# A change to a kernel

A Trainium2 kernel in raw Bass. Each change is traced through the code before it is run; then its result is given, and at the end why.

## The inputs

From the reference program:

~~~python
kernel_name = 'mk_adaln_attn_ffn_d1_seqx_r8_28af5c'
~~~

The reference program's inputs, by name, type and shape:

~~~text
x: float32 [16, 128, 128]
cond_1024: float32 [16, 128]
L0_cond_gate_w: float32 [384, 4]
L0_cond_gate_b: float32 [4]
L0_cond_time_w: float32 [128, 8]
L0_cond_time_b: float32 [8]
L0_cond_ew1: float32 [4, 128, 512]
L0_cond_eb1: float32 [4, 512]
L0_cond_ew2: float32 [4, 512, 128]
L0_cond_eb2: float32 [4, 128]
L0_cond_sw1: float32 [128, 512]
L0_cond_sb1: float32 [512]
L0_cond_sw2: float32 [512, 128]
L0_cond_sb2: float32 [128]
L0_attn_in_proj_w: float32 [772, 128]
L0_attn_conv_w: float32 [512, 4]
L0_attn_conv_b: float32 [512]
L0_attn_dt_bias: float32 [4]
L0_attn_A_log: float32 [4]
L0_attn_D: float32 [4]
L0_attn_norm_w: float32 [256]
L0_attn_out_proj_w: float32 [128, 256]
L0_cond2_weight_matrix: float32 [256, 128]
L0_cond2_W_proj: float32 [128, 128]
L0_cond2_b_proj: float32 [128]
L0_ffn_w1: float32 [512, 128]
L0_ffn_b1: float32 [512]
L0_ffn_w2: float32 [128, 512]
L0_ffn_b2: float32 [128]
~~~

## The kernel

This version passes the check below. Parts that the changes do not touch are left out, as marked.

~~~python
import concourse.bass as bass
from concourse import mybir
from contextlib import ExitStack
import math
class Order:
    def __init__(self, eng, sem):
        self.eng, self.sem, self.count = eng, sem, 0
    def step(self, ins):
        self.count += 1
        ins.then_inc(self.sem, 1)
        return self.count
    def wait(self, mark=None):
        self.eng.wait_ge(self.sem, self.count if mark is None else mark)
    def link(self, ins):
        self.step(ins)
        self.wait()
def build(nc, x, cond, gate_w, gate_b, time_w, time_b, ew1, eb1, ew2, eb2, sw1, sb1, sw2, sb2,
# ... lines 18 to 21 left out
    f16 = mybir.dt.float16
# ... lines 23 to 25 left out
    P = 128
    B, L, DM = x.shape
    E = gate_w.shape[1]
    H = sw1.shape[1]
    HC = H // P
# ... lines 31 to 33 left out
    HD = DI // NH
    CD = conv_w.shape[0]
    JC = CD // P
    KW = conv_w.shape[1]
    F = f_w1.shape[0]
    FC = F // P
    GB = 4
    NG = B // GB
    GT = GB * L
    GP = GB // 2
    L3 = L // 3
    EPS = 1e-5
    MAGIC = 1.5 * 2.0 ** 23
    K = 2
# ... lines 48 to 53 stand in the diff
        def sb(name, shape, dt=f32):
            return ctx.enter_context(nc.sbuf_tensor(name, shape, dt))
        def sem(name):
            return ctx.enter_context(nc.semaphore(name))
        bank = [ctx.enter_context(nc.psum_tensor(f"bank{i}", [P, 512], f32)) for i in range(8)]
        dA_dram = nc.dram_tensor("dA_dram", [NG - 1, GR * L], f32).ap()
        x_tok = sb("x_tok", [P, B, DM])
        x_hi = sb("x_hi", [P, B * L], f16)
        x_lo = sb("x_lo", [P, B * L], f16)
        c_hi = sb("c_hi", [P, B * L], f16)
        c_lo = sb("c_lo", [P, B * L], f16)
        c_grp = sb("c_grp", [P, GB, DM])
        res = sb("res", [P, B, DM])
        up_nat = sb("up_nat", [P, E + 1, H])
        up_hi = sb("up_hi", [P, (E + 1) * H], f16)
        up_lo = sb("up_lo", [P, (E + 1) * H], f16)
        down = sb("down", [P, (E + 1) * HC * DM])
        eb1_rows = sb("eb1_rows", [E * HC, P])
        eb1_cols = sb("eb1_cols", [P, E, HC])
        NR = 64 + E + 1
        b2_rows = sb("b2_rows", [NR, DM])
        b2_first = sb("b2_first", [NR, DM], f16)
        b2_parts = sb("b2_parts", [NR, DM], f16)
        C_SB1 = 0
        C_CB = C_SB1 + HC
# ... lines 79 to 94 left out
        in_hi = sb("in_hi", [P, TAP0 + KW * BC], f16)
        in_lo = sb("in_lo", [P, TAP0 + KW * BC], f16)
# ... lines 97 to 124 left out
        mask_rows = sb("mask_rows", [P, NR])
        mask_T = sb("mask_T", [NR, P])
# ... lines 127 to 130 left out
        gmax = sb("gmax", [P, B])
        gsum = sb("gsum", [P, B])
        gtop = sb("gtop", [P, B])
        rank = sb("rank", [P, B, E])
        numbers = sb("numbers", [1, B, K, E])
        first_col = sb("first_col", [1, B * K])
        offset = sb("offset", [1, B * K], mybir.dt.int32)
        pick = sb("pick", [P, B, K, E])
        w_all = sb("w_all", [P, B, E + 1])
        w_slot = sb("w_slot", [P, B, K])
        w_row = sb("w_row", [NR, B])
        w_first = sb("w_first", [NR, B], f16)
# ... lines 143 to 149 stand in the diff
        dt_all = sb("dt_all", [P, B, NH])
        dA_all = sb("dA_all", [P, GR])
        dA_row = sb("dA_row", [GR, L])
        dA_bc = sb("dA_bc", [P, GB, NH * L])
        z_act = sb("z_act", [P, JI, GT])
        xD = sb("xD", [P, JI, GT])
        xbc = sb("xbc", [P, JC, GT])
        g_sb = sb("g_sb", [P, GT])
        x_dt = sb("x_dt", [P, GB, DI])
        mixer = sb("mixer", [P, GB, NH * L])
        y_g = sb("y_g", [P, JI, GT])
        mod = y_g[:, 0, 0:128].rearrange("p (b n) -> p b n", n=2 * E)
        gate_sum, gl, shift, prob, w_tok = (y_g[:, 0, 128 + 64 * n:192 + 64 * n].rearrange("p (b e) -> p b e", e=E) for n in range(5))
        w_pick = y_g[:, 1, 0:128].rearrange("p (b k e) -> p b k e", k=K, e=E)
        w_own = y_g[0:NR, 1, 128:208].rearrange("p (b e) -> p b e", e=E + 1)
# ... lines 165 to 167 left out
        bias_prod = mixer[:, 3, 0:GB * K * HC * E].rearrange("p (u c e) -> p u c e", c=HC, e=E)
        y_sq = sb("y_sq", [P, JI, GT])
# ... lines 170 to 172 left out
        r_T = sb("r_T", [P, GT])
# ... lines 174 to 194 left out
        wmean_127 = sb("wmean_127", [P, 2])
        e_grp = sb("e_grp", [P, GB, DM])
        e_sq = sb("e_sq", [P, GT])
        q1_f = sb("q1_f", [P, GT])
        q1 = sb("q1", [P, GT], bf16)
        q1_T = sb("q1_T", [P, GT], bf16)
        h_sq = sb("h_sq", [P, F])
        q2 = sb("q2", [P, GB, F], bf16)
        q2_T = sb("q2_T", [P, GB, F], bf16)
        y_out = sb("y_out", [P, GB, DM])
        names = """proj_in cond_in shared_in down_s_in downs_in bias_in in_in ffn_in gate_in mix_in rows_in eb1_in
            dA_out dA_in out_sent v_order p_order ident_ready idle_ready consts
# ... lines 207 to 213 stand in the diff
            xr_psum x_tap_ready x_conv_ready x_ready bc_psum bc_ready z_psum z_ready xD_ready xs_T_psum x_dt_ready g_psum g_copied scan_done mix_ready
            y_psum y_g_ready y_sq_ready y_sum_ready ss_psum ms_ready yr_ready out_proj_psum r_grp_ready res_b2_ready
            rT_psum rT_ready e_psum e_ready ssq1 rr1 q1_ready q1T_psum q1T_ready h_psum h_pre_ready h_act_ready
            ssq2 rr2 q2_f_ready q2_ready q2T_psum q2T_ready o_psum y_out_ready""".split()
        s = {n: sem(n) for n in names}
        experts_in = [sem(f"experts_in{n}") for n in range(E // 2)]
        x_in = [sem(f"x_in{g}") for g in range(NG)]
        EB1, MASK, LOGIT = 64, 128, 256
        X_BANK = (7, 4, 5, 6)
        ROWS = 4
        LAST = NG - 1
        def col(c, n=1):
            return cols[:, c:c + n]
        IN_PARTS = ((slice(0, X0), bank[7][:, 0:X0]), (slice(X0, TAP0), bank[6][:, DI:2 * DI]),
                    (slice(TAP0, TAP0 + 2 * BC), bank[4][:, :]), (slice(TAP0 + 2 * BC, TAP0 + 4 * BC), bank[5][:, :]))
# ... lines 229 to 236 left out
        def shared_bank(g, c):
            return bank[c % 2] if g else bank[(0, 1, 2, 7)[c]]
# ... lines 239 to 242 left out
        def span(p=None):
            return slice(0, GB) if p is None else slice(2 * p, 2 * p + 2)
        def over(p=None, n=DM):
            return slice(0, GB * n) if p is None else slice(2 * p * n, (2 * p + 2) * n)
        def pair_cols(p):
            return slice(p * 2 * L, (p + 1) * 2 * L)
        block = ctx.enter_context(nc.Block())
        @block.sync
        def _(sp):
# ... lines 252 to 254 left out
            sp.dma_start(up_nat[:, E, :], sw1).then_inc(s["shared_in"], 16)
            small = ((sb1.rearrange("(c p) -> c p", p=P), C_SB1),
# ... lines 257 to 261 left out
            for lo in range(0, E, 2):
                sp.dma_start(up_nat[:, lo:lo + 2, :], ew1[lo:lo + 2, :, :].rearrange("e d h -> d e h"))\
                    .then_inc(experts_in[lo // 2], 16)
            sp.dma_start(down[:, E * H:].rearrange("p (c d) -> p c d", d=DM),
                         sw2.rearrange("(c p) d -> p c d", p=P)).then_inc(s["down_s_in"], 16)
            sp.dma_start(down[:, 0:E * H].rearrange("p (c d) -> p c d", d=DM),
                         ew2.rearrange("e (c p) d -> p (e c) d", p=P)).then_inc(s["downs_in"], 16)
            for lo in (0, 32, 64):
                for dst, src in ((b2_rows[lo:lo + E, :], eb2),
                                 (b2_rows[lo + E:lo + E + 1, :], sb2.rearrange("(c p) -> c p", p=P))):
# ... lines 272 to 307 left out
        def _(pool):
# ... lines 309 to 329 left out
            for e in range(E):
                order.step(pool.memset(number[:, e:e + 1], float(e * H)))
            order.step(pool.memset(w_all[:, :, :], 1.0))
            for rows_of in (mask_rows, b2_parts, select, uw_rows):
# ... lines 334 to 337 left out
            for lo in (0, 32, 64):
                order.step(pool.tensor_copy(mask_rows[:, lo:lo + E + 1], mask[:, :]))
            for lo in (0, 32, 64):
                order.link(pool.tensor_copy(select[lo:lo + B, :], ident[lo:lo + B, lo:lo + B]))
# ... lines 342 to 345 left out
            order.step(pool.tensor_tensor(third_w[:, 0:2, :], gate_w_sb[:, 0:1, :].broadcast_to([P, 2, E]), gate_w_sb[:, 1:3, :], ALU.add))
            order.wait()
            pool.tensor_tensor(third_w[:, 2, :], third_w[:, 0, :], gate_w_sb[:, 2, :], ALU.add).then_inc(s["third_w_ready"], 1)
            order.step(pool.tensor_copy(identb[:, :], ident[:, :]))
            for h in range(NH):
                order.step(pool.tensor_copy(ident4[:, h, :], ident[:, :]))
            order.wait()
            pool.sem_inc(s["consts"], 1)
            def bias_weights(g):
                if g:
                    pool.wait_ge(s["down_s_done"], g)
                pool.tensor_tensor(w_mask_T[:, :, :],
# ... lines 358 to 363 stand in the diff
                pool.tensor_tensor(grp(res, g), c_grp[:, :, :].rearrange("p b d -> p (b d)"), grp(x_tok, g), ALU.add)\
                    .then_inc(s["res_ready"], 1)
            def times_tap(k):
                pool.tensor_tensor(in_tap[k], in_nat[:, 2 * JI:, :],
                                   conv_w_sb[:, JI:, k:k + 1].broadcast_to([P, JC - JI, DM]), ALU.mult)\
                    .then_inc(s["in_tap_ready"], 1)
            def round_weights():
                pool.wait_ge(s["wmean_ready"], 1)
                for k, (nat, q) in enumerate(((w1_nat[:, :, :].rearrange("p c d -> p (c d)"),
                                               w1_q[:, :, :].rearrange("p c d -> p (c d)")),
                                              (w2_nat[:, :], w2_q[:, :]))):
                    order.link(pool.tensor_scalar(wtmp[:, k, :], nat, wscale[:, k:k + 1], MAGIC, ALU.mult, ALU.add))
                    order.link(pool.tensor_scalar(wtmp[:, k, :], wtmp[:, k, :], MAGIC, 1.0, ALU.subtract, ALU.min))
                    pool.tensor_scalar(q, wtmp[:, k, :], -1.0, None, ALU.max).then_inc(s["w_q_ready"], 1)
            def times_D(g):
# ... lines 379 to 384 left out
                pool.tensor_tensor(xD[:, :, :], xbc[:, 0:JI, :], D_col[:, :].unsqueeze(2).broadcast_to([P, JI, GT]),
                                   ALU.mult).then_inc(s["xD_ready"], 1)
            def norm_power(g, p=None):
                pool.wait_ge(s["ms_ready"], done(g, p))
                pool.tensor_tensor(y_r[:, span(p)], y_ms[:, span(p)], minus_half[:, span(p)], ALU.pow)\
                    .then_inc(s["yr_ready"], 1)
            def add_b2(g):
                pool.wait_ge(s["r_grp_ready"], (g + 1) * GB)
                pool.tensor_tensor(res[:, g * GB:(g + 1) * GB, :], r_grp[:, :, :],
                                   b2_sb[:, :].unsqueeze(1).broadcast_to([P, GB, DM]), ALU.add)\
                    .then_inc(s["res_b2_ready"], 1)
            def quant_power(g, k, p=None):
                pool.wait_ge(s[f"ssq{k + 1}"], g * GB + batches(p).stop)
                order.link(pool.tensor_scalar(ms[:, g % 2, k, span(p)], ssq[:, g % 2, k, span(p)], EPS * (DM, F)[k], None,
                                              ALU.add))
# ... lines 400 to 405 stand in the diff
            order.link(pool.tensor_tensor(b2_parts[64:NR, :], b2_rows[64:NR, :], b2_first[64:NR, :], ALU.subtract))
            pool.wait_ge(s["w_T_ready"], 1)
            bias_weights(0)
            pool.wait_ge(s["up_lo_ready"], E + 1)
            pool.wait_ge(s["in_in"], 16 * 7)
            for k in range(KW):
                times_tap(k)
            round_weights()
            pool.wait_ge(s["out_ready"], 1)
            for j in range(JI):
# ... lines 416 to 421 stand in the diff
                if g == LAST:
                    break
                bias_weights(g + 1)
                times_D(g)
                if g:
                    quant_power(g - 1, 1)
                norm_power(g)
                add_b2(g)
            f, m = LAST - 1, LAST
            norm_power(m, 0)
            norm_power(m, 1)
            quant_power(m, 0, 0)
# ... lines 434 to 439 left out
        def _(act):
# ... lines 441 to 446 left out
            def x_first(g):
                act.wait_ge(s["thirds_ready"], g + 1)
                act.activation(x_hi[:, g * GT:(g + 1) * GT], bank[X_BANK[g]][:, :], ACT.Copy, scale=XS)\
                    .then_inc(s["x_hi_ready"], 1)
            def up_first(e):
                act.activation(up_hi[:, e * H:(e + 1) * H], up_nat[:, e, :], ACT.Copy, scale=WS)\
# ... lines 453 to 455 left out
            act.activation(cond_silu[:, :], col(C_COND, B), ACT.Silu).then_inc(s["silu_ready"], 1)
            act.preload_act_table_set("exp_and_others")
            act.wait_ge(s["mod_psum"], 1)
            both = bank[1][:, 0:2 * E * B].rearrange("p (b n) -> p b n", n=2 * E)
            act.activation(mod[:, :, 0:E], both[:, :, 0:E], ACT.Copy, bias=1.0).then_inc(s["mod_ready"], 1)
            act.copy(mod[:, :, E:], both[:, :, E:]).then_inc(s["mod_ready"], 1)
            act.wait_ge(s["shared_in"], 16)
            up_first(E)
            for e in range(E):
                act.wait_ge(experts_in[e // 2], 16)
                up_first(e)
            act.wait_ge(s["gl_ready"], 1)
            act.activation(prob[:, :, :], shift[:, :, :], ACT.Exp).then_inc(s["prob_exp"], 1)
            def shared_gelu(g, c):
# ... lines 470 to 479 stand in the diff
                    act.wait_ge(s["slot_bias_ready"], g + 1)
                if g * U + u >= 4:
                    act.wait_ge(s["down_done"], g * U + u - 3)
                b, k = g * GB + u // K, u % K
                for c in range(HC):
                    at = slice(c * L, (c + 1) * L)
                    ins = act.activation(hid[:, u % 4, at], bank[u % 2][:, at], ACT.Gelu_apprx_tanh,
                                         bias=slot_bias[:, b, k, c:c + 1], scale=1.0 / (XS * WS))
                ins.then_inc(s["gelu_done"], 1)
            def copy_shared(g):
                act.wait_ge(s["down_s_done"], g + 1)
# ... lines 491 to 497 stand in the diff
                               scale=CS).then_inc(s["c_hi_ready"], 1)
            def in_first(n):
                at, src = IN_PARTS[n]
                act.wait_ge(s["in_psum"], n + 1)
                act.activation(in_hi[:, at], src, ACT.Copy, scale=IS).then_inc(s["in_hi_ready"], 1)
            def magnitudes():
                act.wait_ge(s["ffn_in"], 64)
                act.activation(wabs[:, 0, :], w1_nat[:, :, :].rearrange("p c d -> p (c d)"), ACT.Abs,
                               accum_out=wsum[:, 0:1]).then_inc(s["abs_done"], 1)
                act.activation(wabs[:, 1, :], w2_nat[:, :], ACT.Abs, accum_out=wsum[:, 1:2])\
                    .then_inc(s["abs_done"], 1)
            def copy_weights_T():
                for k, dst in enumerate((w1_qT[:, :], w2_qT[:, :, :].rearrange("p c d -> p (c d)"))):
                    act.wait_ge(s["w_qT_psum"], k + 1)
                    act.copy(dst, bank[6 + k][:, 0:256].bitcast(bf16)).then_inc(s["w_qT_ready"], 1)
            def step_exp(g):
# ... lines 514 to 517 left out
                act.activation(dt_t[1][:, :], dt_t[0][:, :], ACT.Exp, scale=-1.0).then_inc(s["dt_exp"], 1)
# ... lines 519 to 521 left out
            def decay_exp(g):
                act.wait_ge(s["dt_mul"], g + 1)
                act.activation(dA_all[:, :], dt_t[0][:, :], ACT.Exp, scale=-1.0).then_inc(s["dt_exp"], 1)
            def last_tap(g, j):
# ... lines 526 to 529 left out
                act.activation(xbc[:, j, :], bank[4 + j][:, :], ACT.Copy, scale=conv_w_sb[:, j, KW - 1:KW])\
                    .then_inc(s["x_tap_ready"], 1)
            def silu_x(g, j):
                act.wait_ge(s["x_conv_ready"], g * XC + j + 1)
                act.activation(xbc[:, j, :], xbc[:, j, :], ACT.Silu, bias=col(C_CB + j),
                               scale=1.0 / (CS * IS)).then_inc(s["x_ready"], 1)
            def silu_bc(g, n):
# ... lines 537 to 539 left out
                act.activation(xbc[:, JI + n, :], bank[n][:, :], ACT.Silu, bias=col(C_CB + JI + n),
                               scale=1.0 / (CS * IS)).then_inc(s["bc_ready"], 1)
            def silu_z(g, j):
# ... lines 543 to 545 left out
                act.activation(z_act[:, j, :], bank[j][:, :], ACT.Silu, scale=1.0 / (CS * IS)).then_inc(s["z_ready"], 1)
            def copy_g(g):
# ... lines 548 to 550 left out
                act.copy(g_sb[:, :], bank[0 if g == LAST else 2][:, :]).then_inc(s["g_copied"], 1)
# ... lines 552 to 556 left out
            def copy_r_T(g, p=None):
# ... lines 558 to 561 left out
                act.copy(r_T[:, over(p, L)], src).then_inc(s["rT_ready"], 1)
            def copy_e(g, p=None):
# ... lines 564 to 567 left out
                act.copy(e_grp[:, span(p), :].rearrange("p b d -> p (b d)"), src).then_inc(s["e_ready"], 1)
# ... lines 569 to 574 left out
            def copy_q1_T(g, p=None):
# ... lines 576 to 578 left out
                if p is None:
                    act.copy(q1_T[:, :], bank[7][:, 0:GT // 2].bitcast(bf16)).then_inc(s["q1T_ready"], 1)
                else:
                    act.activation(q1_T[:, over(p, L)], bank[p][:, 0:2 * L], ACT.Copy, bias=-MAGIC)\
# ... lines 583 to 589 left out
                    act.wait_ge(s["ssq2"], g * GB + b)
                act.activation(h_sq[:, :], h_of(g)[:, b, :], ACT.Square,
                               accum_out=ssq[:, g % 2, 1, b:b + 1]).then_inc(s["ssq2"], 1)
            def copy_q2_T(g, b):
                act.wait_ge(s["q2T_psum"], g * GB + b + 1)
                if g:
                    act.wait_ge(s["o_psum"], g)
                act.activation(q2_T[:, b, :], ffn_bank(g, b)[:, :], ACT.Copy, bias=-MAGIC).then_inc(s["q2T_ready"], 1)
            def condition():
                act.wait_ge(s["u_psum"], 1)
                act.activation(u_T[:, :], bank[6][:, 0:B], ACT.Gelu, bias=col(C_PB)).then_inc(s["u_ready"], 1)
            for c in range(HC):
# ... lines 602 to 607 stand in the diff
            in_first(1)
            copy_shared(0)
            slot_gelu(0, 2)
# ... lines 611 to 616 stand in the diff
            slot_gelu(0, 6)
            slot_gelu(0, 7)
            shared_gelu(1, 0)
            first_parts(0, 0)
            shared_gelu(1, 1)
# ... lines 622 to 627 stand in the diff
                step_log(g)
                decay_exp(g)
                last_tap(g, 0)
                last_tap(g, 1)
                silu_bc(g, 0)
                silu_bc(g, 1)
                if f >= 0:
                    copy_q1_T(f)
                silu_z(g, 0)
                silu_x(g, 0)
                silu_z(g, 1)
                silu_x(g, 1)
# ... lines 640 to 642 left out
                elif g < LAST:
# ... lines 644 to 661 left out
                if f < 0:
                    copy_weights_T()
                slot_gelu(e, U - 1)
                first_parts(e, 0)
                copy_r_T(g)
                if e < LAST:
                    shared_gelu(e + 1, 0)
                copy_e(g)
                squares_1(g)
                if e < LAST:
                    shared_gelu(e + 1, 1)
                first_parts(e, 1)
# ... lines 674 to 679 stand in the diff
            squares(m, 1)
            gelu(f, 0)
            gelu(f, 1)
            copy_r_T(m, 0)
            copy_r_T(m, 1)
            copy_e(m, 0)
            squares_1(m, 0)
            copy_e(m, 1)
            squares_1(m, 1)
            gelu(f, 2)
            gelu(f, 3)
            squares_2(f, 0)
# ... lines 692 to 706 left out
        def _(dve):
            order = Order(dve, s["v_order"])
            v, link = nc.vector, order.link
            def exact_parts(whole, rest, parts, n):
                for k in range(3):
                    link(v.tensor_copy(parts[0:n, k, :], whole))
                    if k < 2:
                        link(v.tensor_tensor(rest[0:n, k, :], whole, parts[0:n, k, :], ALU.subtract))
                        whole = rest[0:n, k, :]
            def x_second(g):
                dve.wait_ge(s["x_hi_ready"], g + 1)
                at = slice(g * GT, (g + 1) * GT)
                v.scalar_tensor_tensor(out=x_lo[:, at], in0=bank[X_BANK[g]][:, :], scalar=XS, in1=x_hi[:, at],
                                       op0=ALU.mult, op1=ALU.subtract).then_inc(s["x_lo_ready"], 1)
            def up_second(e):
                dve.wait_ge(s["up_hi_ready"], 1 if e == E else e + 2)
                v.scalar_tensor_tensor(out=up_lo[:, e * H:(e + 1) * H], in0=up_nat[:, e, :], scalar=WS,
                                       in1=up_hi[:, e * H:(e + 1) * H], op0=ALU.mult, op1=ALU.subtract)\
                    .then_inc(s["up_lo_ready"], 1)
# ... lines 726 to 736 left out
            v.tensor_copy(col(C_COND, B), bank[3][:, C_COND:C_END]).then_inc(s["cols_ready"], 1)
# ... lines 738 to 757 left out
            v.tensor_tensor(shift[:, :, :], gl[:, :, :], gmax[:, :].unsqueeze(2).broadcast_to([P, B, E]), ALU.subtract)                .then_inc(s["gl_ready"], 1)
            dve.wait_ge(s["consts"], 1)
            link(v.tensor_tensor(gt[:, :, :, :], gl[:, :, :].unsqueeze(2).broadcast_to([P, B, E, E]),
                                 gl[:, :, :].unsqueeze(3).broadcast_to([P, B, E, E]), ALU.subtract))
# ... lines 762 to 769 left out
            v.tensor_scalar(offset[:, :], first_col[:, :], float((E - 1) * H), None, ALU.min).then_inc(s["offset_ready"], 1)
# ... lines 771 to 774 left out
            order.step(v.tensor_copy(eb1_cols[:, :, :].rearrange("p e c -> p (e c)"), bank[3][:, EB1:EB1 + E * HC]))
            order.step(v.tensor_copy(mask_T[:, :], bank[3][0:NR, MASK:MASK + P]))
# ... lines 777 to 779 left out
            def slot_biases(g):
                at = slice(g * GB, (g + 1) * GB)
                link(v.tensor_tensor(bias_prod[:, :, :, :],
                                     pick[:, at, :, :].rearrange("p b k e -> p (b k) e").unsqueeze(2).broadcast_to([P, GB * K, HC, E]),
                                     eb1_cols[:, :, :].rearrange("p e c -> p c e").unsqueeze(1).broadcast_to([P, GB * K, HC, E]),
                                     ALU.mult))
                link(v.tensor_reduce(slot_bias[:, at, :, :].rearrange("p b k c -> p (b k) c"), bias_prod[:, :, :, :], AX.X, ALU.add))
                dve.sem_inc(s["slot_bias_ready"], 1)
            slot_biases(0)
            dve.wait_ge(s["prob_exp"], 1)
            order.step(v.scalar_tensor_tensor(out=w_all[:, :, 0:E], in0=rank[:, :, :], scalar=float(K), in1=prob[:, :, :],
                                              op0=ALU.is_lt, op1=ALU.mult))
            link(v.tensor_reduce(gsum[:, :], prob[:, :, :], AX.X, ALU.add))
            link(v.tensor_reduce(gtop[:, :], w_all[:, :, 0:E], AX.X, ALU.add))
            link(v.scalar_tensor_tensor(out=gtop[:, :], in0=gsum[:, :], scalar=1e-8, in1=gtop[:, :], op0=ALU.mult, op1=ALU.add))
            link(v.reciprocal(gtop[:, :], gtop[:, :]))
# ... lines 796 to 801 stand in the diff
            order.wait()
            link(v.tensor_tensor(w_T[32:64, :], w_row[32:64, :], w_first[32:64, :], ALU.subtract))
            dve.sem_inc(s["w_T_ready"], 1)
            for g in range(1, NG):
                x_second(g)
            link(v.tensor_tensor(w_tok[:, :, :], w_all[:, :, 0:E], mask[:, 0:E].unsqueeze(1).broadcast_to([P, B, E]), ALU.mult))
            link(v.tensor_tensor(w_pick[:, :, :, :], pick[:, :, :, :], w_tok[:, :, :].unsqueeze(2).broadcast_to([P, B, K, E]),
                                 ALU.mult))
            w_slot_at = order.step(v.tensor_reduce(w_slot[:, :, :].rearrange("p b k -> p (b k)"),
                                                   w_pick[:, :, :, :].rearrange("p b k e -> p (b k) e"), AX.X, ALU.add))
            for g in range(1, NG):
                slot_biases(g)
            def add_slots(g, p):
                dve.wait_ge(s["y_s_copied"], g + 1)
                dve.wait_ge(s["down_done"], g * U + 4 * p + 4)
# ... lines 817 to 819 left out
                for k in range(K):
                    for b in range(2):
                        if k:
                            order.wait(first[b])
                        ins = v.scalar_tensor_tensor(out=c_grp[:, 2 * p + b, :], in0=at[:, b, k, :],
                                                     scalar=w_slot[:, g * GB + 2 * p + b, k:k + 1],
                                                     in1=c_grp[:, 2 * p + b, :], op0=ALU.mult, op1=ALU.add)
                        if k:
                            ins.then_inc(s["y_added"], 1)
                        else:
                            first.append(order.step(ins))
            def second_parts(g, p):
                dve.wait_ge(s["c_hi_ready"], g * GP + p + 1)
                at = slice(g * GT + 2 * p * L, g * GT + (2 * p + 2) * L)
                v.scalar_tensor_tensor(out=c_lo[:, at], in0=bank[2 + p][:, 0:2 * L], scalar=CS,
                                       in1=c_hi[:, at], op0=ALU.mult, op1=ALU.subtract)\
                    .then_inc(s["c_lo_ready"], 1)
            def in_second(n):
                at, src = IN_PARTS[n]
                dve.wait_ge(s["in_hi_ready"], n + 1)
                v.scalar_tensor_tensor(out=in_lo[:, at], in0=src, scalar=IS, in1=in_hi[:, at],
                                       op0=ALU.mult, op1=ALU.subtract).then_inc(s["in_ready"], 1)
            def out_weights():
                dve.wait_ge(s["in_psum"], 2)
                for j in range(JI):
                    order.step(v.tensor_scalar(out_T[:, j, :], bank[6][:, j * P:(j + 1) * P], col(C_NW + j), None, ALU.mult))
                for h in range(NH):
                    lo = h % 2 * HD
                    order.step(v.tensor_copy(D_col[lo:lo + HD, h // 2:h // 2 + 1], D_all[lo:lo + HD, h:h + 1]))
# ... lines 849 to 866 left out
            def step_sizes(g):
# ... lines 868 to 875 left out
                v.scalar_tensor_tensor(out=dt_t[0][:, :], in0=dts, scalar=2.0, in1=dt_raw[:, :],
                                       op0=ALU.mult, op1=ALU.subtract).then_inc(s["dt_in"], 1)
            def step_sums(g):
# ... lines 879 to 881 left out
                link(v.scalar_tensor_tensor(out=dt_t[1][:, :], in0=dt_t[2][:, :], scalar=1.0, in1=dt_t[1][:, :],
                                            op0=ALU.subtract, op1=ALU.subtract))
            def step_decays(g):
                dts = steps(g)
                dve.wait_ge(s["dt_ln"], g + 1)
                link(v.tensor_tensor(dt_t[3][:, :], dt_t[3][:, :], dt_t[1][:, :], ALU.subtract))
# ... lines 888 to 965 left out
            def add_residual(g, p=None):
                dve.wait_ge(s["out_proj_psum"], done(g, p))
                dve.wait_ge(s["yr_ready"], done(g, p))
                dve.wait_ge(s["res_ready"], g + 1)
# ... lines 970 to 1001 left out
            def round_1(g, p=None):
# ... lines 1003 to 1008 left out
                if not as_f32(g, 0):
# ... lines 1010 to 1012 left out
                    ins = v.tensor_scalar(q1[:, over(p)], q1_f[:, over(p)], MAGIC, None, ALU.subtract)
# ... lines 1014 to 1029 left out
            def whole_2(g, b):
# ... lines 1031 to 1033 left out
                v.tensor_scalar(q2[:, b, :], h_of(g)[:, b, :], MAGIC, None, ALU.subtract).then_inc(s["q2_ready"], 1)
            def copy_q2_T(g, b):
# ... lines 1036 to 1038 left out
                if as_f32(g, 1):
                    v.tensor_scalar(q2_T[:, b, :], ffn_bank(g, b)[:, :], MAGIC, None, ALU.subtract)\
# ... lines 1041 to 1043 left out
            def output(g, p=None):
                dve.wait_ge(s["o_psum"], done(g, p))
                dve.wait_ge(s["res_b2_ready"], g + 1)
                if g:
                    dve.wait_ge(s["out_sent"], g * 16)
                for b in batches(p):
                    at = slice(b * DM, (b + 1) * DM) if p is None else slice(b % 2 * DM, (b % 2 + 1) * DM)
                    ins = v.scalar_tensor_tensor(out=y_out[:, b, :], in0=bank[7 if p is None else 6 + p][:, at],
                                                 scalar=qk[:, g % 2, 1, b:b + 1], in1=res[:, g * GB + b, :],
                                                 op0=ALU.mult, op1=ALU.add)
                ins.then_inc(s["y_out_ready"], 1)
            in_second(0)
            in_second(1)
            out_weights()
# ... lines 1058 to 1063 stand in the diff
            second_parts(0, 1)
            for g in range(NG):
                f, e = g - 1, g + 1
                step_sizes(g)
                if f >= 0:
                    scales_in(f, 0)
                step_sums(g)
                step_decays(g)
                if f >= 0:
                    round_1(f)
                decay_starts(g)
                if f >= 0:
# ... lines 1076 to 1196 left out
        def _(pe):
            mm, tr = pe.matmul, pe.transpose
            def keep_busy(n, w, moving):
                for _ in range(n):
                    mm(bank[0][:, :], w, moving, start=True, stop=True)
# ... lines 1202 to 1220 left out
            mm(both, ones[:, :], time_prod[:, :, :], start=True, stop=False)
            mm(both, ones[0:1, :], time_b_sb[:, :].unsqueeze(1).broadcast_to([1, B, 2 * E]),
# ... lines 1223 to 1227 left out
            mm(logits, ones[:, :], gate_sum[:, :, :], start=True, stop=False)
            mm(logits, ones[0:1, :], gate_b_sb[:, :].unsqueeze(1).broadcast_to([1, B, E]), start=False, stop=True)                .then_inc(s["gate_psum"], 1)
            def three(dst, w_hi, w_lo, m_hi, m_lo):
                mm(dst, w_hi, m_hi, start=True, stop=False)
                mm(dst, w_hi, m_lo, start=False, stop=False)
                return mm(dst, w_lo, m_hi, start=False, stop=True)
            def shared_up(g, c):
                if c >= 2 and g:
                    pe.wait_ge(s["gelu_s_done"], g * HC + c - 1)
                elif g:
                    pe.wait_ge(s["gelu_done"], (g - 1) * U + U - 1 + c)
                elif c == 3:
                    pe.wait_ge(s["x_lo_ready"], 1)
                w = slice(E * H + c * P, E * H + (c + 1) * P)
                at = slice(g * GT, (g + 1) * GT)
                three(shared_bank(g, c)[:, :], up_hi[:, w], up_lo[:, w], x_hi[:, at], x_lo[:, at])\
                    .then_inc(s["up_s_done"], 1)
            def shared_down(g):
                pe.wait_ge(s["gelu_s_done"], (g + 1) * HC)
                if g:
# ... lines 1248 to 1257 stand in the diff
                ins.then_inc(s["down_s_done"], 1)
            def slot_up(g, u, e_at):
                if u >= 2:
                    pe.wait_ge(s["gelu_done"], g * U + u - 1)
                elif g:
                    pe.wait_ge(s["z_ready"], (g - 1) * JI + u + 1)
                else:
                    pe.wait_ge(s["gelu_s_done"], u + 1)
                at = slice(g * GT + u // K * L, g * GT + (u // K + 1) * L)
                for c in range(HC):
                    w = bass.ds(e_at[u] + c * P, P)
                    ins = three(bank[u % 2][:, c * L:(c + 1) * L], up_hi[:, w], up_lo[:, w],
                                x_hi[:, at], x_lo[:, at])
                ins.then_inc(s["up_done"], 1)
            def slot_down(g, u, e_at):
                p = u // 4
                if u == 0:
                    if g:
                        pe.wait_ge(s["g_copied"], g)
                    else:
                        pe.wait_ge(s["gelu_s_done"], 3)
                if u == 4:
                    pe.wait_ge(s["y_s_copied"], g + 1)
                pe.wait_ge(s["gelu_done"], g * U + u + 1)
                dst = bank[2 + p][:, u % 4 * DM:(u % 4 + 1) * DM]
                for c in range(HC):
                    ins = mm(dst, hid[:, u % 4, c * L:(c + 1) * L], down[:, bass.ds(e_at[u] + c * DM, DM)],
                             start=(c == 0), stop=(c == HC - 1))
                ins.then_inc(s["down_done"], 1)
            def transpose_c(g, p):
                pe.wait_ge(s["y_added"], g * GB + 2 * p + 2)
                for b in range(2):
                    ins = tr(bank[2 + p][:, b * L:(b + 1) * L], c_grp[:, 2 * p + b, :], ident[:, :])
                ins.then_inc(s["c_T_psum"], 1)
            def slot_experts(g):
                _, values = nc.values_load_multi_w_load_instructions(
                    offset[0:1, g * U:(g + 1) * U], engines=(mybir.EngineType.PE,), min_val=0, max_val=(E - 1) * H,
# ... lines 1295 to 1304 left out
            def project_dt(g):
                pe.wait_ge(s["in_ready"], 1)
                pe.wait_ge(s["c_lo_ready"], g * GP + 2)
                w = slice(DI, DI + NH)
                for b in range(GB):
                    at = slice(g * GT + b * L, g * GT + (b + 1) * L)
                    ins = three(bank[3][:, b * NH:(b + 1) * NH], c_hi[:, at], c_lo[:, at], in_hi[:, w], in_lo[:, w])
                ins.then_inc(s["dt_psum"], 1)
            def broadcast_dA(b):
# ... lines 1314 to 1317 left out
                for h in range(NH):
                    r = b * NH + h
                    ins = mm(bank[3 - b % 2][:, h * L:(h + 1) * L], dA_all[:, r:r + 1].broadcast_to([P, P]),
# ... lines 1321 to 1325 left out
            def x_proj(g, j):
# ... lines 1327 to 1330 left out
                w, at = slice(X0 + j * P, X0 + (j + 1) * P), slice(g * GT, (g + 1) * GT)
                three(bank[4 + j][:, :], in_hi[:, w], in_lo[:, w], c_hi[:, at], c_lo[:, at]).then_inc(s["xr_psum"], 1)
            def conv_proj(g, n, taps):
                if taps[0] == 0:
                    if g < LAST:
                        pe.wait_ge(s["gelu_s_done"], (g + 1) * HC + 3 + n)
                    else:
                        pe.wait_ge(s["gelu_done"], g * U + U - 1 + n)
                dst = bank[n][:, :].rearrange("p (b t) -> p b t", t=L)
                hi = c_hi[:, g * GT:(g + 1) * GT].rearrange("p (b t) -> p b t", t=L)
                lo = c_lo[:, g * GT:(g + 1) * GT].rearrange("p (b t) -> p b t", t=L)
                for k in taps:
                    w0 = TAP0 + (KW - 1 - k) * BC + n * P
                    w = slice(w0, w0 + P)
                    to, of = slice(k, L), slice(0, L - k)
                    mm(dst[:, :, to], in_hi[:, w], hi[:, :, of], start=(k == 0), stop=False)
                    mm(dst[:, :, to], in_hi[:, w], lo[:, :, of], start=False, stop=False)
                    ins = mm(dst[:, :, to], in_lo[:, w], hi[:, :, of], start=False, stop=(k == KW - 1))
                if taps[-1] == KW - 1:
                    ins.then_inc(s["bc_psum"], 1)
            def z_proj(g, j):
                pe.wait_ge(s["bc_ready"], g * 2 + j + 1)
                w, at = slice(j * P, (j + 1) * P), slice(g * GT, (g + 1) * GT)
# ... lines 1354 to 1361 left out
            def c_dot_b(g):
# ... lines 1363 to 1367 left out
                for b in range(GB):
                    ins = mm(bank[0 if g == LAST else 2][:, b * L:(b + 1) * L], xbc[:, JI, b * L:(b + 1) * L],
                             xbc[:, JI + 1, b * L:(b + 1) * L], start=True, stop=True)
                ins.then_inc(s["g_psum"], 1)
            def heads(g, b):
                p = b // 2
                pe.wait_ge(s["x_dt_ready"], g * GP + 2)
                if g == LAST and b % 2 == 0:
                    pe.wait_ge(s["D_diag_ready"], JI)
                    for j in range(JI):
                        mm(bank[4 + p][:, j * 2 * L:(j + 1) * 2 * L], D_diag[:, j, :], xbc[:, j, pair_cols(p)],
                           start=(j == 0), stop=False)
                pe.wait_ge(s["mix_ready"], g * GB + b + 1)
                for h in range(NH):
                    lo = h % 2 * HD
                    at = (h // 2 * 2 + b % 2) * L
                    ins = mm(bank[4 + p][lo:lo + HD, at:at + L], x_dt[:, b, h * HD:(h + 1) * HD],
# ... lines 1385 to 1387 left out
            def out_proj(g, p):
                pe.wait_ge(s["y_g_ready"], g * GP + p + 1)
                to = bank[p] if g == LAST else bank[4][:, pair_cols(p)]
                for b in range(2):
                    at = slice((2 * p + b) * L, (2 * p + b + 1) * L)
                    for j in range(JI):
                        ins = mm(to[:, b * DM:(b + 1) * DM], y_g[:, j, at], out_T[:, j, :],
# ... lines 1395 to 1397 left out
            def sum_squares(g, p=None):
                if p is None:
                    pe.wait_ge(s["y_g_ready"], (g + 1) * GP)
                    pe.wait_ge(s["y_sum_ready"], (g + 1) * GP)
                    for b in range(GB):
                        ins = mm(bank[5][:, b:b + 1], y_sq[:, 0, b * L:(b + 1) * L], ones[:, 0:1],
                                 start=True, stop=True)
                else:
                    pe.wait_ge(s["y_sq_ready"], g * GP + p + 1)
                    for b in batches(p):
                        for j in range(JI):
                            ins = mm(bank[p][:, 2 * DM + b % 2:2 * DM + b % 2 + 1], y_sq[:, j, b * L:(b + 1) * L],
                                     ones[:, 0:1], start=(j == 0), stop=(j == JI - 1))
                ins.then_inc(s["ss_psum"], 1)
            def transpose_r(g, p=None):
# ... lines 1413 to 1415 left out
                for b in batches(p):
                    to = bank[5][:, b * L:(b + 1) * L] if p is None else bank[2 + p][:, b % 2 * L:(b % 2 + 1) * L]
                    ins = tr(to, r_grp[:, b, :], ident[:, :])
                ins.then_inc(s["rT_psum"], 1)
            def mix_condition(g, p=None):
                to = bank[4][:, :] if p is None else bank[4 + p][:, 0:2 * P]
# ... lines 1422 to 1428 left out
                for n, b in enumerate(batches(p)):
                    mm(to[:, n * P:(n + 1) * P], select[:, g * GB + b:g * GB + b + 1].broadcast_to([96, P]),
                       uw_rows[:, :], start=(n == 0), stop=False)
            def mix_product(g, p=None):
                to = bank[4][:, :] if p is None else bank[4 + p][:, 0:2 * P]
                pe.wait_ge(s["rT_ready"], done(g, p))
                for n, b in enumerate(batches(p)):
                    ins = mm(to[:, n * P:(n + 1) * P], r_T[:, b * L:(b + 1) * L], mix_sb[:, 1, :],
                             start=False, stop=(b == batches(p).stop - 1))
                ins.then_inc(s["e_psum"], 1)
            def transpose_q1(g, p=None):
# ... lines 1440 to 1442 left out
                elif g:
# ... lines 1444 to 1453 left out
            def ffn_up(g, b):
# ... lines 1455 to 1457 left out
                else:
                    if b >= 2:
                        pe.wait_ge(s["h_pre_ready"], g * GB + b - 1)
                    elif g:
                        pe.wait_ge(s["q2T_ready"], g * GB)
                mm(ffn_bank(g, b)[:, :], q1_T[:, b * L:(b + 1) * L], w1_qT[:, :], start=True, stop=True)\
# ... lines 1464 to 1477 left out
            def ffn_down(g, p=None):
# ... lines 1479 to 1482 left out
                for n, b in enumerate(batches(p)):
                    if p is not None:
                        pe.wait_ge(s["q2T_ready"], g * GB + b + 1)
                    for c in range(FC):
                        ins = mm(bank[7 if p is None else 6 + p][:, n * DM:(n + 1) * DM], q2_T[:, b, c * L:(c + 1) * L],
# ... lines 1488 to 1490 left out
            pe.wait_ge(s["up_lo_ready"], 1)
# ... lines 1492 to 1498 left out
            tr(bank[3][:, EB1:EB1 + E * HC], eb1_rows[:, :], ident[0:E * HC, 0:E * HC])
            tr(bank[3][0:NR, MASK:MASK + P], mask_rows[:, :], ident[:, :]).then_inc(s["consts_psum"], 1)
# ... lines 1501 to 1503 left out
            pe.wait_ge(s["up_lo_ready"], E + 1)
            slot_up(0, 0, e_at)
            slot_up(0, 1, e_at)
            pe.wait_ge(s["down_s_in"], 16)
            shared_down(0)
            pe.wait_ge(s["in_in"], 16 * 7)
            pe.wait_ge(s["gelu_s_done"], HC)
# ... lines 1511 to 1534 left out
            mm(bank[7][:, 0:2], ones[:, :], wsum[:, :], start=True, stop=True).then_inc(s["sum_psum"], 1)
# ... lines 1536 to 1547 left out
            for g in range(NG):
# ... lines 1549 to 1560 left out
                else:
                    pe.wait_ge(s["out_ready"], 1)
                    pe.wait_ge(s["proj_in"], 16)
                    mm(bank[6][:, 0:B], proj_sb[:, :], col(C_COND, B), start=True, stop=True).then_inc(s["u_psum"], 1)
# ... lines 1565 to 1580 left out
                if f < 0:
                    pe.wait_ge(s["u_ready"], 1)
                    pe.wait_ge(s["mix_in"], 16)
                    mm(bank[6][0:B, 0:P], u_T[:, :], mix_sb[:, 0, :], start=True, stop=True).then_inc(s["uw_psum"], 1)
# ... lines 1585 to 1695 left out
~~~

## The check

Each version is built for the chip and then run in the instruction-level simulator with its race detector on. The run must end, and the outputs must be finite and agree with the reference within bounds. A version can fail by a data race, a semaphore race, a deadlock, NaN or inf, wrong values, a read of memory that it has not written, or a refusal by the build. The simulator fills memory that was never written with NaN and refuses most reads of bytes that still belong to an earlier tile.

## Change 1, to the kernel above

~~~diff
--- before.py
+++ after.py
@@ -48,6 +48,8 @@
     U = GB * K
     GR = GB * NH
     XS, WS, CS, IS = 8.0, 1024.0, 8.0, 64.0
+    HS, DS = 8.0, 1024.0
+    BW, BS = 128.0, HS * DS / 128.0
     XC = JI
     ctx = ExitStack()
     with ctx:
@@ -143,7 +145,11 @@
         w_T = sb("w_T", [NR, B])
         w_mask_T = sb("w_mask_T", [NR, GB, L], f16)
         slot_bias = sb("slot_bias", [P, B, K, HC])
-        hid_s = sb("hid_s", [P, 2, HC, GT])
+        hid_s = sb("hid_s", [P, HC, GT])
+        hs_hi = sb("hs_hi", [P, HC, GT], f16)
+        hs_lo = sb("hs_lo", [P, HC, GT], f16)
+        down_hi = up_nat[:, E, 0:H // 2].bitcast(f16)
+        down_lo = up_nat[:, E, H // 2:H].bitcast(f16)
         hid = sb("hid", [P, 4, HC * L])
         dt_raw = sb("dt_raw", [P, GR])
         dt_t = [sb(f"dt_t{i}", [P, GR]) for i in range(4)]
@@ -207,7 +213,7 @@
             x_T_psum x_hi_ready x_lo_ready cols_psum cols_ready smalls_ready thirds_ready third_w_ready silu_ready time_prod_ready mod_psum mod_ready
             gate_prod_ready gate_psum gl_ready prob_exp offset_ready w_T_ready slot_bias_ready consts_psum
             w_mask_T_ready up_hi_ready up_lo_ready u_psum u_ready uw_psum uw_ready
-            up_s_done gelu_s_done up_done gelu_done down_s_done down_done y_s_copied y_added res_ready
+            up_s_done gelu_s_done hs_hi_ready hs_lo_ready down_scaled down_hi_ready down_lo_ready up_done gelu_done down_s_done down_done y_s_copied y_added res_ready
             c_T_psum c_hi_ready c_lo_ready dt_psum dt_in dt_exp dt_w dt_ln dt_mul dA_ready dA_T_psum dA_row_ready dA_psum D_diag_ready
             in_psum in_hi_ready in_ready in_tap_ready out_ready
             abs_done sum_psum wmean_ready w_q_ready w_qT_psum w_qT_ready
@@ -358,6 +364,12 @@
                                    w_T[:, g * GB:(g + 1) * GB].unsqueeze(2).broadcast_to([NR, GB, L]),
                                    mask_T[:, :].unsqueeze(1).broadcast_to([NR, GB, L]), ALU.mult)\
                     .then_inc(s["w_mask_T_ready"], 1)
+            def shared_second(g, c):
+                pool.wait_ge(s["hs_hi_ready"], (g - 1) * HC + c + 1)
+                if g > 1:
+                    pool.wait_ge(s["down_s_done"], g)
+                pool.scalar_tensor_tensor(out=hs_lo[:, c, :], in0=hid_s[:, c, :], scalar=HS, in1=hs_hi[:, c, :],
+                                          op0=ALU.mult, op1=ALU.subtract).then_inc(s["hs_lo_ready"], 1)
             def residual(g):
                 pool.wait_ge(s["y_added"], (g + 1) * GB)
                 pool.wait_ge(s["dA_ready"], g + 1)
@@ -400,6 +412,7 @@
                 pool.tensor_tensor(rr[:, g % 2, k, span(p)], ms[:, g % 2, k, span(p)], minus_half[:, span(p)], ALU.pow)\
                     .then_inc(s[f"rr{k + 1}"], 1)
             pool.wait_ge(s["bias_in"], 16 * 6)
+            order.link(pool.tensor_scalar(b2_rows[:, :], b2_rows[:, :], BS, None, ALU.mult))
             for lo in (0, 32):
                 order.link(pool.tensor_copy(b2_parts[lo:lo + E + 1, :], b2_rows[lo:lo + E + 1, :]))
             order.link(pool.tensor_copy(b2_first[64:NR, :], b2_rows[64:NR, :]))
@@ -416,6 +429,9 @@
                 pool.tensor_scalar(D_diag[:, j, :], ident[:, :], D_col[:, j:j + 1], None, ALU.mult)\
                     .then_inc(s["D_diag_ready"], 1)
             for g in range(NG):
+                if g < LAST:
+                    for c in range(HC):
+                        shared_second(g + 1, c)
                 if g:
                     quant_power(g - 1, 0)
                 residual(g)
@@ -470,10 +486,17 @@
                 act.wait_ge(s["up_s_done"], g * HC + c + 1)
                 if g + c == 0:
                     act.wait_ge(s["smalls_ready"], 1)
-                if g >= 2:
-                    act.wait_ge(s["down_s_done"], g - 1)
-                act.activation(hid_s[:, g % 2, c, :], shared_bank(g, c)[:, :], ACT.Gelu_apprx_tanh, bias=col(C_SB1 + c),
+                if g == 1:
+                    act.wait_ge(s["down_s_done"], 1)
+                elif g:
+                    act.wait_ge(s["hs_lo_ready"], (g - 2) * HC + c + 1)
+                act.activation(hid_s[:, c, :], shared_bank(g, c)[:, :], ACT.Gelu_apprx_tanh, bias=col(C_SB1 + c),
                                scale=1.0 / (XS * WS)).then_inc(s["gelu_s_done"], 1)
+            def shared_first(g, c):
+                act.wait_ge(s["gelu_s_done"], g * HC + c + 1)
+                if g > 1:
+                    act.wait_ge(s["down_s_done"], g)
+                act.activation(hs_hi[:, c, :], hid_s[:, c, :], ACT.Copy, scale=HS).then_inc(s["hs_hi_ready"], 1)
             def slot_gelu(g, u):
                 act.wait_ge(s["up_done"], g * U + u + 1)
                 if u == 0:
@@ -491,7 +514,8 @@
                 if g:
                     act.wait_ge(s["c_T_psum"], g * GP)
                     act.wait_ge(s["res_ready"], g)
-                act.copy(c_grp[:, :, :].rearrange("p b d -> p (b d)"), bank[3][:, :]).then_inc(s["y_s_copied"], 1)
+                act.activation(c_grp[:, :, :].rearrange("p b d -> p (b d)"), bank[3][:, :], ACT.Copy, scale=1.0 / (HS * DS))\
+                    .then_inc(s["y_s_copied"], 1)
             def first_parts(g, p):
                 act.wait_ge(s["c_T_psum"], g * GP + p + 1)
                 act.activation(c_hi[:, g * GT + 2 * p * L:g * GT + (2 * p + 2) * L], bank[2 + p][:, 0:2 * L], ACT.Copy,
@@ -602,6 +626,8 @@
                 shared_gelu(0, c)
                 if c < 3:
                     x_first(c + 1)
+            act.wait_ge(s["down_s_in"], 16)
+            act.activation(down[:, E * H:], down[:, E * H:], ACT.Copy, scale=HS * DS).then_inc(s["down_scaled"], 1)
             slot_gelu(0, 0)
             in_first(0)
             slot_gelu(0, 1)
@@ -611,6 +637,9 @@
             slot_gelu(0, 3)
             in_first(2)
             magnitudes()
+            act.wait_ge(s["down_scaled"], 1)
+            act.wait_ge(s["up_lo_ready"], 1)
+            act.activation(down_hi, down[:, E * H:], ACT.Copy, scale=1.0 / HS).then_inc(s["down_hi_ready"], 1)
             slot_gelu(0, 4)
             in_first(3)
             slot_gelu(0, 5)
@@ -622,6 +651,8 @@
             first_parts(0, 1)
             shared_gelu(1, 2)
             shared_gelu(1, 3)
+            for c in range(HC):
+                shared_first(1, c)
             for g in range(NG):
                 f, e = g - 1, g + 1
                 step_exp(g)
@@ -674,6 +705,8 @@
                 if e < LAST:
                     shared_gelu(e + 1, 2)
                     shared_gelu(e + 1, 3)
+                    for c in range(HC):
+                        shared_first(e + 1, c)
             f, m = LAST - 1, LAST
             act.preload_act_table_set("gelu_and_others")
             squares(m, 0)
@@ -796,6 +829,7 @@
             link(v.tensor_tensor(w_all[:, :, 0:E], w_all[:, :, 0:E], gtop[:, :].unsqueeze(2).broadcast_to([P, B, E]), ALU.mult))
             link(v.tensor_tensor(w_own[:, :, :], w_all[0:NR, :, :], select[0:NR, 0:E + 1].unsqueeze(1).broadcast_to([NR, B, E + 1]),
                                  ALU.mult))
+            link(v.tensor_scalar(w_own[:, :, :], w_own[:, :, :], BW, None, ALU.mult))
             link(v.tensor_reduce(w_row[:, :], w_own[:, :, :], AX.X, ALU.add))
             link(v.tensor_copy(w_first[:, :], w_row[:, :]))
             order.step(v.tensor_copy(w_T[:, :], w_first[:, :]))
@@ -1058,6 +1092,9 @@
             in_second(2)
             weight_means()
             in_second(3)
+            dve.wait_ge(s["down_hi_ready"], 1)
+            v.scalar_tensor_tensor(out=down_lo, in0=down[:, E * H:], scalar=1.0 / HS, in1=down_hi,
+                                   op0=ALU.mult, op1=ALU.subtract).then_inc(s["down_lo_ready"], 1)
             add_slots(0, 0)
             second_parts(0, 0)
             add_slots(0, 1)
@@ -1248,10 +1285,20 @@
                     pe.wait_ge(s["dA_row_ready"], g)
                 else:
                     pe.wait_ge(s["slot_bias_ready"], 1)
+                    pe.wait_ge(s["down_scaled"], 1)
+                if g:
+                    pe.wait_ge(s["hs_lo_ready"], g * HC)
+                    pe.wait_ge(s["down_lo_ready"], 1)
                 for b in range(GB):
+                    to = bank[3][:, b * DM:(b + 1) * DM]
                     for c in range(HC):
-                        mm(bank[3][:, b * DM:(b + 1) * DM], hid_s[:, g % 2, c, b * L:(b + 1) * L],
-                           down[:, E * H + c * DM:E * H + (c + 1) * DM], start=(b + c == 0), stop=False)
+                        at, w = slice(b * L, (b + 1) * L), slice(c * DM, (c + 1) * DM)
+                        if g:
+                            mm(to, hs_hi[:, c, at], down_hi[:, w], start=(b + c == 0), stop=False)
+                            mm(to, hs_hi[:, c, at], down_lo[:, w], start=False, stop=False)
+                            mm(to, hs_lo[:, c, at], down_hi[:, w], start=False, stop=False)
+                        else:
+                            mm(to, hid_s[:, c, at], down[:, E * H + c * DM:E * H + (c + 1) * DM], start=(b + c == 0), stop=False)
                 pe.wait_ge(s["w_mask_T_ready"], g + 1)
                 for b in range(GB):
                     ins = mm(bank[3][:, b * DM:(b + 1) * DM], w_mask_T[:, b, :], b2_parts[:, :], start=False, stop=(b == GB - 1))
~~~

### Trace

1. Hunks in order.
 - Scales: HS=8, DS=1024, BW=128, BS=8·1024/128=64.
 - Buffers: `hid_s` loses its parity dimension; `hs_hi`/`hs_lo` are new f16 `[P, HC, GT]`; `down_hi`/`down_lo` are f16 views inside `up_nat[:, E, :]`.
 - Five semaphores: `hs_hi_ready`, `hs_lo_ready`, `down_scaled`, `down_hi_ready`, `down_lo_ready`.
 - Pool: `shared_second`; an in-place scaling of `b2_rows[:, :]` by BS; calls to `shared_second(g + 1, c)` at the head of its loop.
 - ACT: new waits in `shared_gelu`; `shared_first`; `copy_shared` scales by 1/(HS·DS); `down[:, E * H:]` scaled in place; `down_hi` written; calls of `shared_first`.
 - DVE: `w_own` multiplied by BW; `down_lo` written.
 - PE: `shared_down` takes three f16 products for g>0 and waits on the new semaphores.

2. Space and shapes. The bank tuple `(0, 1, 2, 7)[c]` gives HC=4, and one 512-column bank filled by GT=GB·L gives L=128. `x_hi` as `[P, B * L]` and the transposes give DM=128. Old `hid_s` took 2·4·512·4 = 16384 bytes per partition; the new one takes 8192 and the two f16 buffers take 4096 each. The total does not change. `up_nat[:, E, 0:H // 2]` is 256 fp32 words, or 512 f16 values, which equals HC·DM. The view covers its slices `c * DM:(c + 1) * DM`.

3. Does `down_hi` overwrite `sw1` while it is still read? The readers are `up_first(E)` on ACT and `up_second(E)` on DVE. The latter waits `up_hi_ready` ≥ 1 and then gives `up_lo_ready`. ACT now has `act.wait_ge(s["up_lo_ready"], 1)` before writing. PE's own wait on `up_lo_ready` 1 before its first products fits E being the first slice done. Both readers have finished. DVE's write of `down_lo` follows `down_hi_ready`, so it is ordered too.

4. In-place `down`. ACT waits `down_s_in` 16, scales by 8192 and increments `down_scaled`; PE waits `down_scaled` 1 at g=0. ACT waits for it again before reading the region for `down_hi`. Later DVE and PE accesses only read, through `down_hi_ready` and `down_lo_ready`. Nothing is unordered here.

5. Reuse of `hid_s`.
 - g=0 writes it for PE.
 - g=1 waits `down_s_done` 1, so PE's fp32 read is over.
 - g=2 waits `hs_lo_ready` c+1, so pool's read of group 1 chunk c is over; that instruction itself waited for `hs_hi_ready`, which covers ACT's read.
 - g=3 waits 4+c+1.
 
 `shared_first(1, c)` waits `gelu_s_done` 4+c+1, so ACT's own read after write has a semaphore.

6. Reuse of `hs_hi` and `hs_lo`. For g=2 both writers wait `down_s_done` 2, meaning `shared_down(1)` is complete. PE at g=1 waits `hs_lo_ready` 4, at g=2 8, at g=3 12. Pool gives four per group for groups 1, 2 and 3, since `if g < LAST` runs g=0, 1, 2. The counts match exactly.

7. Can the pool queue block a producer that it needs? At pool g=0 the wait is on ACT's `shared_first(1, c)`, issued before ACT's loop; those need `shared_up(1, c)`, gated by `gelu_done` 7 and 8 and by `gelu_s_done`, and `down_s_done` 1, none fed by `residual(0)`. At pool g=1 the wait is for `hs_hi_ready` 5..8, from the end of ACT's loop 0; that needs `down_s_done` 2, and PE gets `hs_lo_ready` 4 from pool's g=0. `quant_power(0, 0)` comes after it in pool's queue, and DVE uses its result through `scales_in(f, 0)` with f=0 in loop 1. The shape repeats one group later. Parts of the ACT and PE loops are left out, but the printed waits form no cycle.

8. Scaling values. Group 0 gives hid·(8192·w). Later groups give (8·hid)·(1024·w), also 8192. The bias gives 128·64 = 8192, and `copy_shared` divides by 8192. `BW` multiplies weights that were normalised, so f16 holds about 128 at most. The arithmetic agrees.

9. `w_own` in place covers NR rows. It comes from `w_all`, which has a memset of 1.0, and `select`, which stands in the `rows_of` list with the other padded tensors. The preceding `link` orders it, and nothing unwritten is read.

10. `pool.scalar_tensor_tensor`: its operands are all in SBUF, which respects the Trainium skill's rule that GpSimd cannot access PSUM. Whether this engine takes that instruction form, the Trainium skill does not say; a slight doubt remains.

11. `b2_rows` in place: `pool.tensor_scalar(b2_rows[:, :], b2_rows[:, :], BS, None, ALU.mult)`. Which rows have been written? The tensor is `sb("b2_rows", [NR, DM])` with NR = 64+E+1. The fills are `for lo in (0, 32, 64)` into `b2_rows[lo:lo + E, :]` and the single row `lo + E`. With E=8 (implied by pairs of experts; any E below 31 leaves a gap), rows 0..8, 32..40 and 64..72 are written. Six transfers match `pool.wait_ge(s["bias_in"], 16 * 6)`, so no further transfer is counted.

12. Rows 9..31 and 41..63 then have no writer among the printed lines. The `rows_of` list is `(mask_rows, b2_parts, select, uw_rows)`; it names `b2_parts`, not `b2_rows`. The old accesses took only `b2_rows[lo:lo + E + 1, :]` for lo 0 and 32, and `b2_rows[64:NR, :]`, which stay on written rows. The new instruction reads all 73 partitions, so it reads 46 rows that nobody wrote. Lines 309 to 329 are left out and cannot be checked.

13. Would the bad rows reach an output? Later copies still take only the written rows, and `b2_parts` holds its fill elsewhere. NaN would stay in `b2_rows`. The failure is the read itself, which the check names as a fault, not a wrong output.

14. Weighing. The hand-offs of `hid_s`, `hs_hi`, `hs_lo`, `down` and `up_nat` are ordered, and the scales agree. The read of the gap rows of `b2_rows` occurs on every schedule and early, before the bias parts are formed. The forecast is a refused read of memory never written; NaN on the way is the same fault seen one step later.

Verdict before the run: it reads memory that it has not written, or goes out of bounds (chance of passing: 8 in 100).

### Result

The version was refused by the build.

~~~text
ValueError: I-200: Engine Pool is invalid for TensorScalarPtr instruction. Must be DVE. A scalar_tensor_tensor runs only on the Vector engine (DVE), and the compiler refuses the program. Use nc.vector.scalar_tensor_tensor
  line 1740, in kernel: build(nc, *args)
  line 313, in build: @block.gpsimd
  line 434, in _: shared_second(g + 1, c)
  line 371, in shared_second: pool.scalar_tensor_tensor(out=hs_lo[:, c, :], in0=hid_s[:, c, :], scalar=HS, in1=hs_hi[:, c, :],
~~~

## Trying a fix

The build refuses `pool.scalar_tensor_tensor(out=hs_lo[:, c, :], ...)` at line 371, reached from `shared_second(g + 1, c)` at line 434: that form runs only on DVE. Step 10 left exactly this question open. It is the only printed Pool call of the form, and the change added it. A repair can form HS·`hid_s` − `hs_hi` on Pool with forms that the kernel already uses there, `tensor_scalar` and `tensor_tensor`, which leaves the DVE queue as it is. The product can stay in `hid_s`, because `hs_hi_ready` covers ACT's read and the next gelu writer waits for `hs_lo_ready`. The refusal came before any run, so steps 11 and 12 still stand: the scaling of `b2_rows[:, :]` spans gap rows that no printed line writes. It is cut to the three row ranges that are filled and used.

~~~diff
--- before.py
+++ after.py
@@ -369,6 +369,7 @@
                 if g > 1:
                     pool.wait_ge(s["down_s_done"], g)
-                pool.scalar_tensor_tensor(out=hs_lo[:, c, :], in0=hid_s[:, c, :], scalar=HS, in1=hs_hi[:, c, :],
-                                          op0=ALU.mult, op1=ALU.subtract).then_inc(s["hs_lo_ready"], 1)
+                order.link(pool.tensor_scalar(hid_s[:, c, :], hid_s[:, c, :], HS, None, ALU.mult))
+                pool.tensor_tensor(hs_lo[:, c, :], hid_s[:, c, :], hs_hi[:, c, :], ALU.subtract)\
+                    .then_inc(s["hs_lo_ready"], 1)
             def residual(g):
                 pool.wait_ge(s["y_added"], (g + 1) * GB)
@@ -413,5 +414,6 @@
                     .then_inc(s[f"rr{k + 1}"], 1)
             pool.wait_ge(s["bias_in"], 16 * 6)
-            order.link(pool.tensor_scalar(b2_rows[:, :], b2_rows[:, :], BS, None, ALU.mult))
+            for lo in (0, 32, 64):
+                order.link(pool.tensor_scalar(b2_rows[lo:lo + E + 1, :], b2_rows[lo:lo + E + 1, :], BS, None, ALU.mult))
             for lo in (0, 32):
                 order.link(pool.tensor_copy(b2_parts[lo:lo + E + 1, :], b2_rows[lo:lo + E + 1, :]))
~~~

Both Pool forms already appear in the kernel, `tensor_tensor` also with mixed fp32 and f16 operands. Multiplying by 8 is exact, so the remainder is unchanged. The `link` orders the product before the subtraction, and one `hs_lo_ready` increment per chunk keeps every count. No buffer is added. The new write to `hid_s` follows ACT's read and precedes its next gelu. What remains is a fault in the left-out loops, such as a queue order that blocks, which the refusal may have hidden. Chance of passing: 82 in 100.

The patched version passed the check.

The run confirms that the build accepts the split on Pool and that every printed hand-off holds in the simulator; the patched version was not run on a chip. The patch cures the fault and keeps the three f16 products. It gives up the single-pass remainder: each chunk takes two Pool instructions with a wait between them. The `b2_rows` hunk was not tested alone, so whether the whole-tensor scaling would have failed is unproven.

## Why change 1 failed

The deciding rule comes from the build's message: the scalar-and-tensor form in one pass is accepted on the Vector engine only. Buffers, shapes and waits play no part in this refusal, which names the engine; the build stops before any simulation.

Before the change, every printed call of this form was made by DVE, as `v.scalar_tensor_tensor`, and Pool's elementwise work used `tensor_tensor`, `tensor_scalar` and `tensor_copy`. Group 0 never passes through `shared_second`, so PE still reads its `hid_s` values unscaled.

On a chip. The build refuses this version, so no program exists and nothing reaches a chip.

The trace in hindsight. The forecast was wrong at step 10. It reached the right line, then weighed where the operands lie and left the question whether the engine takes the form as "a slight doubt". The printed code gave a warning: every earlier `scalar_tensor_tensor` is `v.scalar_tensor_tensor`.

Step 14 also ranked wrongly, since a build refusal precedes any read of memory.

Steps 11 and 12 miscount. E is not 8: `gate_sum` and its fellows hold 64 = B·E columns and `w_own` holds 80 = B·(E + 1), so B=16 and E=4. NR is then 69. The written rows are 0..4, 32..36 and 64..68, which leaves 54 gap rows, not 46.

The suspected read of those gap rows was never simulated. The patched version does not have it: its second hunk scales `b2_rows[lo:lo + E + 1, :]` for lo 0, 32 and 64.

To carry over. When a change puts an instruction form on an engine where the kernel has not used it, check that the engine accepts that form. Here the build allows `scalar_tensor_tensor` on the Vector engine only, whatever memory its operands are in.
